# A change to a kernel

A Trainium2 kernel in Tile for eight cores. Each change is traced through the code before it is run; then its result is given, and at the end why.

## The inputs

From the reference program:

~~~python
kernel_name = 'mk_flamingo_gated_d1_seqx_r4_a3a7af'
~~~

The reference program's inputs, by name, type and shape, before any split over the cores:

~~~text
x: bfloat16 [16, 256, 256]
ctx_1024: bfloat16 [16, 256, 256]
g_xattn: bfloat16 [1]
g_ffn: bfloat16 [1]
L0_xattn_wq: bfloat16 [256, 256]
L0_xattn_wk: bfloat16 [256, 256]
L0_xattn_wv: bfloat16 [256, 256]
L0_ffn_Wg: bfloat16 [8, 256]
L0_ffn_W1: bfloat16 [8, 704, 256]
L0_ffn_W2: bfloat16 [8, 704, 256]
L0_ffn_W3: bfloat16 [8, 256, 704]
~~~

## The kernel

This version passes the check below.

~~~python
import concourse.bass as bass
from concourse import mybir
from concourse.dve_ops import TENSOR_MUL_SAT, TENSOR_SCALAR_MUL_SAT
from concourse.libnrt import ArmIdentity, fabric_of
F32 = mybir.dt.float32
BF = mybir.dt.bfloat16
FH = mybir.dt.float16
I32 = mybir.dt.int32
U32 = mybir.dt.uint32
AF = mybir.ActivationFunctionType
ALU = mybir.AluOpType
AX = mybir.AxisListType
ET = mybir.EngineType
GROUPS = [list(range(8))]
BIG = 3.0e38
def input_shard_spec():
    ax = ("core_a", "core_b", "hbm")
    return {
        "x": (ax, None, None),
        "ctx_1024": (ax, None, None),
        "L0_ffn_W1": (ax, None, None),
        "L0_ffn_W2": (ax, None, None),
        "L0_ffn_W3": (ax, None, None),
    }
def chip_arms():
    arms = {}
    for k in range(128):
        a = ArmIdentity(k, n=128)
        arms[a.logical] = a
    return arms
def kernel(tc, ins, outs):
    nc = tc.nc
    x_d, c_d = ins["x"], ins["ctx_1024"]
    w1_d, w2_d, w3_d = ins["L0_ffn_W1"], ins["L0_ffn_W2"], ins["L0_ffn_W3"]
    out_d = outs[0]
    V, A, G, T, SP = nc.vector, nc.scalar, nc.gpsimd, nc.tensor, nc.sync
    arms, fab = chip_arms(), fabric_of(None)
    def root_of(arm):
        t = arms[arm.logical - arm.logical % 8].pa
        return t, fab.reachable_engines(arm.pa.rid, arm.pa.se_id, t.rid, t.se_id)
    with tc.sbuf_pool(name="sb", bufs=1) as sb, tc.psum_pool(name="ps", bufs=1) as pp:
        def tl(name, shape, dt, **kw):
            return sb.tile(shape, dt, name=name, **kw)
        bank = [pp.tile([128, 512], F32, name=f"bank{i}") for i in range(8)]
        def bv(i, dt=F32):
            return bank[i][:] if dt == F32 else bank[i][:].bitcast(dt)
        cyc = [0, 1, 2, 3, 4, 5]
        def nxt():
            i = cyc.pop(0)
            cyc.append(i)
            return i
        with tc.manual_schedule(engines={ET.PE, ET.Activation, ET.DVE, ET.Pool}):
            wc = tl("wc", [128, 11, 256], BF, tag="r3")
            w3 = tl("w3", [128, 2, 704], BF, tag="r0")
            gx = tl("gx", [128, 2], BF)
            wg = tl("wg", [8, 256], BF)
            def warm(n, i=None):
                for _ in range(n):
                    T.matmul(bv(7)[:, 64:512] if i is None else bv(i), lhsT=zz[:, 0:128], rhs=zz[:, 0:448 if i is None else 512], start=True, stop=True)
            wqk = tl("wqk", [128, 3, 2, 256], BF, tag="r2")
            xb = tl("xb", [128, 2, 2, 256], BF)
            cb = tl("cb", [128, 2, 2, 256], BF)
            for i, nm in ((0, "L0_xattn_wq"), (1, "L0_xattn_wk")):
                (SP, A)[i].dma_start(out=wqk[:, i, :, :], in_=ins[nm][:, :].rearrange("(t p) h -> p t h", p=128))
            SP.dma_start(out=cb[:].rearrange("p b j d -> p b (j d)"), in_=c_d[:, :, :].rearrange("b (p j) d -> p b (j d)", j=2))
            A.dma_start(out=xb[:].rearrange("p b j d -> p b (j d)"), in_=x_d[:, :, :].rearrange("b (p j) d -> p b (j d)", j=2))
            SP.dma_start(out=wc[:, 1:6, :], in_=w1_d[0, 0:640, :].rearrange("(p j) d -> p j d", j=5))
            A.dma_start(out=wqk[:, 2, :, :], in_=ins["L0_xattn_wv"][:, :].rearrange("(t p) h -> p t h", p=128))
            SP.dma_start(out=wc[:, 6:11, :], in_=w2_d[0, 0:640, :].rearrange("(p j) d -> p j d", j=5))
            SP.dma_start(out=w3[:], in_=w3_d[0, :, :].rearrange("(t p) h -> p t h", p=128))
            cs, xs = [cb[:, b] for b in range(2)], [xb[:, b] for b in range(2)]
            idb = tl("idb", [128, 128], BF)
            idh = tl("idh", [128, 128], FH)
            ones = tl("ones", [128, 128], BF)
            tri = tl("tri", [128, 128], BF)
            io256 = tl("io256", [128, 256], BF)
            io512 = tl("io512", [128, 512], FH)
            io8 = tl("io8", [128, 8], F32)
            iof = tl("iof", [128, 512], F32, tag="q1")
            zz = tl("zz", [128, 512], BF)
            mh = tl("mh", [128, 4], F32)
            z8 = tl("z8", [128, 8], F32)
            ci = tl("ci", [128, 4], I32)
            wT = tl("wT", [128, 22, 128], BF)
            w3T = tl("w3T", [128, 6, 2, 128], BF)
            WT1 = tl("WT1", [128, 8, 1536], BF)
            WT2 = tl("WT2", [128, 8, 1280], BF)
            W3 = tl("W3", [128, 8, 1536], BF)
            ev = tl("ev", [128, 8, 2, 2, 256], BF)
            V.memset(zz[:], 0.0)
            V.memset(mh[:], -0.5)
            V.memset(z8[:], 0.0)
            for i, v in enumerate((1, 2, 256, 768)):
                V.memset(ci[:, i:i + 1], v)
            dum = tl("dum", [128, 2], F32)
            A.activation(out=dum[:], in_=mh[:, 0:2], func=AF.Tanh)
            G.memset(ones[:], 1.0)
            G.affine_select(out=idb[:], in_=ones[:], compare_op=ALU.is_equal, fill=0.0, base=0,
                            pattern=[[1, 128]], channel_multiplier=-1)
            G.dma_start(out=wg[:], in_=ins["L0_ffn_Wg"][:, :])
            G.dma_start(out=wc[0:64, 0, :], in_=w1_d[0, 640:704, :])
            G.dma_start(out=wc[64:128, 0, :], in_=w2_d[0, 640:704, :])
            G.memset(w3T[64:128, 5, :, :], 0.0)
            G.dma_start(out=gx[:, 0:1], in_=ins["g_xattn"][:].unsqueeze(0).broadcast_to([128, 1]))
            G.dma_start(out=gx[:, 1:2], in_=ins["g_ffn"][:].unsqueeze(0).broadcast_to([128, 1]))
            G.tensor_copy(out=idh[:], in_=idb[:])
            G.affine_select(out=tri[:], in_=ones[:], compare_op=ALU.is_ge, fill=0.0, base=0,
                            pattern=[[1, 128]], channel_multiplier=-1)
            for i in range(6):
                T.matmul(bv(i), lhsT=zz[:, 0:128], rhs=zz[:], start=True, stop=True)
            why = "a group has 256 tokens and 512 pairs"
            _, cr = nc.values_load_multi_w_load_instructions(
                ci[0:1, 0:4], engines=(ET.Activation, ET.DVE, ET.PE), min_val=1, max_val=768, skip_runtime_bounds_check_because=why)
            c1, c2, c256, c768 = cr
            gs = tl("gs", [8, 1], F32)
            wgc = tl("wgc", [8, 256], BF)
            wgf = tl("wgf", [8, 256], F32)
            wgh = tl("wgh", [8, 2, 256], BF)
            wgT = tl("wgT", [128, 2, 2, 8], BF)
            A.activation(out=wgc[:], in_=wg[:], func=AF.Identity, scale=-1.0 / 256, accum_out=gs[:])
            A.activation(out=wgh[:, 0, :], in_=wg[:], func=AF.Identity, bias=gs[:])
            th = tl("th", [128, 2], F32)
            G.tensor_scalar(out=wgf[:], in0=wg[:], scalar1=gs[:], scalar2=None, op0=ALU.add)
            G.tensor_tensor(out=wgh[:, 1, :], in0=wgf[:], in1=wgh[:, 0, :], op=ALU.subtract)
            wcoll = tc.collective(replica_groups=GROUPS, shared_outs=[WT1[:], WT2[:], W3[:]], sems=3, stream="w")
            wcc = wcoll.__enter__()
            def w_tr(blocks, p):
                for i, (t, j) in enumerate(blocks):
                    T.transpose(p[:, i * 128:(i + 1) * 128], wc[:, j, t * 128:(t + 1) * 128], idb[:])
            def w_out(eng, o0, n, p):
                eng(out=wT[:, o0:o0 + n, :].rearrange("p j q -> p (j q)"), in_=p[:, 0:n * 128])
            wqkT = tl("wqkT", [128, 3, 2, 256], BF, tag="r1")
            cx = [tl(f"cx{b}", [128, 2, 2, 2, 128], BF) for b in range(2)]
            def tr_qkv(i, p):
                for ht in range(2):
                    for dt in range(2):
                        T.transpose(p[:, ht * 256 + dt * 128: ht * 256 + dt * 128 + 128],
                                    wqk[:, i, dt, ht * 128:(ht + 1) * 128], idb[:])
            def tr_cx(b, p):
                for w, src in enumerate((cs[b], xs[b])):
                    for dt in range(2):
                        for j in range(2):
                            o = ((w * 2 + dt) * 2 + j) * 128
                            T.transpose(p[:, o:o + 128], src[:, j, dt * 128:(dt + 1) * 128], idb[:])
            def cx_out(b, w, p):
                A.copy(out=cx[b][:, w, :, :, :].rearrange("p t j q -> p (t j q)"), in_=p[:, w * 512:w * 512 + 512])
            for i in (1, 0):
                tr_qkv(i, bv(2, BF)[:, i * 512:(i + 1) * 512])
            V.tensor_copy(out=wqkT[:, 0:2, :, :].rearrange("p i a b -> p (i a b)"), in_=bv(2, BF))
            warm(1, 6)
            tr_cx(0, bv(3, BF))
            cx_out(0, 0, bv(3, BF))
            cx_out(0, 1, bv(3, BF))
            warm(1, 7)
            pm = [bv(m)[:, 0:256] for m in (1, 2)]
            for m in range(2):
                for k in range(2):
                    T.matmul(pm[m], lhsT=wqkT[:, 1, k, m * 128:(m + 1) * 128], rhs=wqkT[:, 0, k, :], start=k == 0, stop=k == 1)
            tr_cx(1, bv(4, BF))
            tr_qkv(2, bv(5, BF)[:, 0:512])
            for hl in range(2):
                for dt in range(2):
                    T.transpose(bv(3, BF)[:, (hl * 2 + dt) * 8:(hl * 2 + dt) * 8 + 8], wgh[:, hl, dt * 128:(dt + 1) * 128], idb[0:8, 0:8])
            for t in range(2):
                w_tr([(t, j) for j in range(1, 6)], bv(7 - t, BF))
            w_tr([(0, 0), (1, 0)], bv(5, BF)[:, 512:768])
            st = tl("st", [128, 4, 6], F32)
            mv = tl("mv", [128, 4, 2], F32)
            rs = tl("rs", [128, 4], F32)
            ms = tl("ms", [128, 2], F32)
            Mh = tl("Mh", [128, 2, 2, 256], BF, tag="q0")
            def x_stat(*qs):
                for q in qs:
                    V.bn_stats(out=st[:, q, :], in_=xs[q // 2][:, q % 2, :])
            def x_agg(b):
                for q in (b * 2, b * 2 + 1):
                    V.bn_aggr(out=mv[:, q, :], in_=st[:, q, :])
            def x_rs(b):
                r = rs[:, b * 2:b * 2 + 2]
                V.tensor_scalar(out=r, in0=mv[:, b * 2:b * 2 + 2, 1], scalar1=1e-5, scalar2=None, op0=ALU.add)
                G.tensor_tensor(out=r, in0=r, in1=mh[:, 0:2], op=ALU.pow)
            for m in range(2):
                V.tensor_reduce(out=ms[:, m:m + 1], in_=pm[m], axis=AX.X, op=ALU.add)
            V.tensor_scalar(out=ms[:], in0=ms[:], scalar1=-1.0 / 256, scalar2=None, op0=ALU.mult)
            for m in range(2):
                A.activation(out=Mh[:, 0, m, :], in_=pm[m], func=AF.Identity, bias=ms[:, m:m + 1])
            for m in range(2):
                V.scalar_tensor_tensor(out=Mh[:, 1, m, :], in0=pm[m], scalar=ms[:, m:m + 1],
                                       in1=Mh[:, 0, m, :], op0=ALU.add, op1=ALU.subtract)
            V.tensor_copy(out=wgT[:].rearrange("p a b c -> p (a b c)"), in_=bv(3, BF)[:, 0:32])
            cx_out(1, 0, bv(4, BF))
            A.copy(out=wqkT[:, 2, :, :].rearrange("p a b -> p (a b)"), in_=bv(5, BF)[:, 0:512])
            w_out(V.tensor_copy, 2, 5, bv(7, BF))
            w_out(V.tensor_copy, 7, 5, bv(6, BF))
            w_out(A.copy, 0, 2, bv(5, BF)[:, 512:768])
            winc1 = wcc.remote_dma_broadcast_einops(
                WT1[:], wT[:, 0:12, :].rearrange("p j q -> p (j q)"), remote_sem=wcc.sems[0], repeat="R p f -> S p R f")
            GW = [tl(f"GW{b}", [128, 2, 2, 256], BF) for b in range(2)]
            vv = [tl(f"vv{b}", [128, 2, 256], FH) for b in range(2)]
            Pt = [tl(f"P{b}", [128, 2, 256], FH) for b in range(2)]
            nb = [tl(f"nb{b}", [128, 2], F32) for b in range(2)]
            sm = [tl(f"sm{b}", [128, 2], F32) for b in range(2)]
            wu = tl("wu", [128, 2, 16], BF)
            vw = [tl(f"vw{b}", [128, 2, 2, 8], FH) for b in range(2)]
            pGv = [bv(i).rearrange("p (m d) -> p m d", m=2) for i in (0, 5)]
            pv = [bv(4 - b) for b in range(2)]
            plv = [[bv(1)[:, 0:256], bv(2)[:, 0:256]], [bv(0)[:, 0:256], bv(1)[:, 0:256]]]
            pu = bv(6)[:, 128:144]
            def gw_mm(b):
                for m in range(2):
                    n = 0
                    for hl in range(2):
                        for k in range(2):
                            T.matmul(pGv[b][:, m, :], lhsT=Mh[:, hl, k, m * 128:(m + 1) * 128],
                                     rhs=cx[b][:, 0, k, :, :].rearrange("p j q -> p (j q)"), start=n == 0, stop=n == 3)
                            n += 1
            def gw_hi(b):
                A.copy(out=GW[b][:, 0, :, :], in_=pGv[b])
            def gw_lo(b):
                V.tensor_tensor(out=GW[b][:, 1, :, :], in0=pGv[b], in1=GW[b][:, 0, :, :], op=ALU.subtract)
            def logits(b, hl):
                for j in range(2):
                    for k in range(2):
                        T.matmul(plv[b][j], lhsT=cx[b][:, 1, k, j, :], rhs=GW[b][:, hl, k, :], start=hl + k == 0, stop=hl + k == 2)
            def s_red(b, j):
                V.tensor_reduce(out=nb[b][:, j:j + 1], in_=plv[b][j], axis=AX.X, op=ALU.max)
            def s_exp(b, j):
                V.scalar_tensor_tensor(out=nb[b][:, j:j + 1], in0=nb[b][:, j:j + 1], scalar=-1.0,
                                       in1=rs[:, b * 2 + j:b * 2 + j + 1], op0=ALU.mult, op1=ALU.mult)
                A.activation(out=Pt[b][:, j, :], in_=plv[b][j], func=AF.Exp, bias=nb[b][:, j:j + 1],
                             scale=rs[:, b * 2 + j:b * 2 + j + 1], accum_out=sm[b][:, j:j + 1])
            def vw_evac(b):
                ps = bv(6 + b)
                V.tensor_copy(out=vw[b][:, 0, :, :].rearrange("p j e -> p (j e)"), in_=ps[:, 0:16])
                V.tensor_tensor(out=vw[b][:, 1, :, :].rearrange("p j e -> p (j e)"), in0=ps[:, 0:16],
                                in1=vw[b][:, 0, :, :].rearrange("p j e -> p (j e)"), op=ALU.subtract)
            def pv_mm(b):
                for j in range(2):
                    for k in range(2):
                        T.matmul(pv[b][:, j * 256:(j + 1) * 256], lhsT=cx[b][:, 0, k, j, :], rhs=wqk[:, 2, k, :], start=k == 0, stop=k == 1)
            def vv_out(b):
                A.copy(out=vv[b][:].rearrange("p j d -> p (j d)"), in_=pv[b])
            def vw_mm(b):
                ps = bv(6 + b)
                for j in range(2):
                    n = 0
                    for k in range(2):
                        for hl in range(2):
                            T.matmul(ps[:, j * 8:j * 8 + 8], lhsT=cx[b][:, 0, k, j, :], rhs=wu[:, hl, k * 8:k * 8 + 8], start=n == 0, stop=n == 3)
                            n += 1
            gw_mm(0)
            gw_hi(0)
            x_stat(0)
            gw_mm(1)
            gw_hi(1)
            gw_lo(0)
            logits(0, 0)
            logits(0, 1)
            x_stat(1)
            x_agg(0)
            x_rs(0)
            s_red(0, 0)
            s_red(0, 1)
            G.iota(iof[:], pattern=[[1, 512]], base=1, channel_multiplier=0,
                   allow_small_or_imprecise_dtypes=True)
            G.tensor_scalar(out=io8[:], in0=iof[:, 0:8], scalar1=-1.0, scalar2=None, op0=ALU.add)
            G.tensor_copy(out=io256[:], in_=iof[:, 0:256])
            G.tensor_copy(out=io512[:], in_=iof[:])
            cx_out(1, 1, bv(4, BF))
            A.activation(out=th[:], in_=gx[:], func=AF.Tanh)
            for m in range(2):
                n = 0
                for k in range(2):
                    for hl in range(2):
                        T.matmul(pu[:, m * 8:m * 8 + 8], lhsT=wqkT[:, 2, k, m * 128:(m + 1) * 128], rhs=wgT[:, hl, k, :],
                                 start=n == 0, stop=n == 3)
                        n += 1
            V.tensor_copy(out=wu[:, 0, :], in_=pu)
            V.tensor_tensor(out=wu[:, 1, :], in0=pu, in1=wu[:, 0, :], op=ALU.subtract)
            w_tr([(0, j) for j in range(6, 11)], bv(3, BF))
            w_out(A.copy, 12, 5, bv(3, BF))
            w_tr([(1, j) for j in range(6, 11)], bv(7, BF))
            s_exp(0, 0)
            s_exp(0, 1)
            w_out(A.copy, 17, 5, bv(7, BF))
            winc2 = wcc.remote_dma_broadcast_einops(
                WT2[:], wT[:, 12:22, :].rearrange("p j q -> p (j q)"), remote_sem=wcc.sems[1], repeat="R p f -> S p R f")
            gw_lo(1)
            pv_mm(0)
            vw_mm(0)
            logits(1, 0)
            logits(1, 1)
            w3p, w3q = bv(3, BF), bv(7, BF)[:, 512:1024]
            def w3_tr(js):
                for j in js:
                    for dt in range(2):
                        o = (j * 2 + dt) * 128
                        if j < 4:
                            T.transpose(w3p[:, o:o + 128], w3[:, dt, 0:640].rearrange("p (q j) -> p j q", j=5)[:, j, :], idb[:])
                        elif j == 4:
                            T.transpose(w3q[:, o - 1024:o - 896], w3[:, dt, 0:640].rearrange("p (q j) -> p j q", j=5)[:, j, :], idb[:])
                        else:
                            T.transpose(w3q[0:64, o - 1024:o - 896], w3[:, dt, 640:704], idb[:])
            def w3_out(a, n, eng):
                if a < 4:
                    eng(out=w3T[:, a:a + n, :, :].rearrange("p j t q -> p (j t q)"), in_=w3p[:, a * 256:(a + n) * 256])
                else:
                    eng(out=w3T[:, 4, :, :].rearrange("p t q -> p (t q)"), in_=w3q[:, 0:256])
                    eng(out=w3T[0:64, 5, :, :].rearrange("p t q -> p (t q)"), in_=w3q[0:64, 256:512])
            def w3_send():
                wi = wcc.remote_dma_broadcast_einops(
                    W3[:], w3T[:].rearrange("p j t q -> p (j t q)"), remote_sem=wcc.sems[2], repeat="R p f -> S p R f")
                wcc.wait_inc(wcc.sems[0], winc1, acquire=[WT1[:]])
                wcc.wait_inc(wcc.sems[1], winc2, acquire=[WT2[:]])
                wcc.wait_inc(wcc.sems[2], wi, acquire=[W3[:]])
                wcoll.__exit__(None, None, None)
            PT = [tl(f"PT{b}", [128, 2, 2, 128], FH) for b in range(2)]
            x1 = [tl(f"x1_{b}", [128, 2, 256], F32) for b in range(2)]
            xtb = [tl(f"xtb{b}", [128, 2, 256], BF) for b in range(2)]
            S = [tl(f"S{b}", [128, 2, 8, 256], BF) for b in range(2)]
            rank = [tl(f"rank{b}", [128, 24], F32) for b in range(2)]
            oh = [tl(f"oh{b}", [128, 2, 2, 8], BF) for b in range(2)]
            wts = [tl(f"wts{b}", [128, 2, 2], F32) for b in range(2)]
            po_ = [None, None]
            mx8 = [tl(f"mx8{b}", [128, 2, 8], F32) for b in range(2)]
            ix8 = [tl(f"ix8{b}", [128, 2, 8], U32) for b in range(2)]
            msk = [tl(f"msk{b}", [128, 2, 8], BF) for b in range(2)]
            posm = [tl(f"posm{b}", [128, 2, 8], F32) for b in range(2)]
            st2 = [tl(f"st2{b}", [128, 2, 6], F32) for b in range(2)]
            mv2 = [tl(f"mv2{b}", [128, 2, 2], F32) for b in range(2)]
            rs2 = [tl(f"rs2{b}", [128, 2], F32) for b in range(2)]
            nbm = [tl(f"nbm{b}", [128, 2], F32) for b in range(2)]
            nbi = [tl(f"nbi{b}", [128, 2, 8], I32) for b in range(2)]
            bas = [tl(f"bas{b}", [128, 8], F32) for b in range(2)]
            def st_scale(b, j):
                V.reciprocal(out=sm[b][:, j:j + 1], in_=sm[b][:, j:j + 1])
                V.tensor_scalar(out=Pt[b][:, j, :], in0=Pt[b][:, j, :], scalar1=sm[b][:, j:j + 1], scalar2=th[:, 0:1],
                                op0=ALU.mult, op1=ALU.mult)
            pPT = [[bv(2, FH)[:, 0:256], bv(5, FH)[:, 0:256]], [bv(2, FH)[:, 0:256], bv(2, FH)[:, 256:512]]]
            def st_tr(b, j):
                for kt in range(2):
                    T.transpose(pPT[b][j][:, kt * 128:kt * 128 + 128], Pt[b][:, j, kt * 128:(kt + 1) * 128], idh[:])
            def st_pt(b, j, eng):
                eng(out=PT[b][:, j, :, :].rearrange("p a c -> p (a c)"), in_=pPT[b][j])
            def st_pv(b):
                po = bv((4, 5)[b]).rearrange("p (j d) -> p j d", j=2)
                po_[b] = po
                ps = bv(6 + b)
                for j in range(2):
                    o = ps[:, 16 + j * 8:24 + j * 8]
                    n = 0
                    for k in range(2):
                        for hl in range(2):
                            T.matmul(o, lhsT=cx[b][:, 1, k, j, :], rhs=wgT[:, hl, k, :], start=n == 0, stop=False)
                            n += 1
                    for kt in range(2):
                        for hl in range(2):
                            n += 1
                            T.matmul(o, lhsT=PT[b][:, j, kt, :], rhs=vw[b][:, hl, kt, :], start=False, stop=n == 8)
            def st_pvo(b):
                po = po_[b]
                for j in range(2):
                    T.matmul(po[:, j, :], lhsT=idb[:], rhs=xs[b][:, j, :], start=True, stop=False)
                    for kt in range(2):
                        T.matmul(po[:, j, :], lhsT=PT[b][:, j, kt, :], rhs=vv[b][:, kt, :], start=False, stop=kt == 1)
            def st_top(b):
                ps = bv(6 + b)
                for j in range(2):
                    V.max(out=mx8[b][:, j, :], in_=ps[:, 16 + j * 8:24 + j * 8])
                for j in range(2):
                    V.max_index(out=ix8[b][:, j, :], in_max=mx8[b][:, j, :], in_values=ps[:, 16 + j * 8:24 + j * 8])
            def st_oh(b):
                V.tensor_tensor(out=oh[b][:], in0=io8[:].unsqueeze(1).unsqueeze(1).broadcast_to([128, 2, 2, 8]),
                                in1=ix8[b][:, :, 0:2].unsqueeze(3).broadcast_to([128, 2, 2, 8]), op=ALU.is_equal)
                V.tensor_tensor(out=msk[b][:], in0=oh[b][:, :, 0, :], in1=oh[b][:, :, 1, :], op=ALU.add)
            def st_rank(b):
                ps = bv(6 + b)
                T.matmul(ps[:, 32:40], lhsT=tri[:], rhs=msk[b][:, 0, :], start=True, stop=True)
                T.matmul(ps[:, 40:48], lhsT=tri[:], rhs=msk[b][:, 1, :], start=True, stop=False)
                T.matmul(ps[:, 40:48], lhsT=ones[:], rhs=msk[b][:, 0, :], start=False, stop=True)
                for j in range(2):
                    T.matmul(ps[:, 48:56], lhsT=ones[:], rhs=msk[b][:, j, :], start=j == 0, stop=j == 1)
            def st_stat(b):
                for j in range(2):
                    V.bn_stats(out=st2[b][:, j, :], in_=po_[b][:, j, :])
            def st_agg(b):
                for j in range(2):
                    V.bn_aggr(out=mv2[b][:, j, :], in_=st2[b][:, j, :])
                V.tensor_scalar(out=rs2[b][:], in0=mv2[b][:, :, 1], scalar1=1e-5, scalar2=None, op0=ALU.add)
                G.tensor_tensor(out=rs2[b][:], in0=rs2[b][:], in1=mh[:, 0:2], op=ALU.pow)
            def st_pos(b):
                ps = bv(6 + b)
                V.tensor_tensor(out=posm[b][:], in0=ps[:, 32:48].rearrange("p (j e) -> p j e", j=2), in1=msk[b][:], op=ALU.mult)
                V.tensor_scalar(out=nbi[b][:, 0, :], in0=ps[:, 48:56], scalar1=1.0, scalar2=None, op0=ALU.max)
            def st_rcopy(b):
                A.copy(out=rank[b][:], in_=bv(6 + b)[:, 32:56])
            def st_nbm(b):
                V.scalar_tensor_tensor(out=nbm[b][:], in0=mv2[b][:, :, 0], scalar=-1.0, in1=rs2[b][:], op0=ALU.mult, op1=ALU.mult)
            def st_xtb(b, js=(0, 1)):
                for j in js:
                    if b == 0 and j == 0:
                        V.tensor_scalar(out=xtb[b][:, j, :], in0=po_[b][:, j, :], scalar1=rs2[b][:, j:j + 1], scalar2=nbm[b][:, j:j + 1],
                                        op0=ALU.mult, op1=ALU.add)
                        continue
                    A.activation(out=xtb[b][:, j, :], in_=po_[b][:, j, :], func=AF.Identity, bias=nbm[b][:, j:j + 1], scale=rs2[b][:, j:j + 1])
            def st_x1(b):
                A.copy(out=x1[b][:], in_=po_[b])
            def st_bas(b):
                cnt = rank[b][:, 16:24]
                V.tensor_tensor_scan(out=bas[b][:], data0=cnt, data1=z8[:], initial=0.0, op0=ALU.add, op1=ALU.add)
                V.tensor_tensor(out=bas[b][:], in0=bas[b][:], in1=cnt, op=ALU.subtract)
                V.tensor_copy(out=nbi[b][:, 1, :], in_=bas[b][:])
                V.scalar_tensor_tensor(out=wts[b][:], in0=mx8[b][:, :, 0:2], scalar=th[:, 1:2],
                                       in1=rs2[b][:].unsqueeze(2).broadcast_to([128, 2, 2]), op0=ALU.mult, op1=ALU.mult)
            def st_S(b, eng, es):
                for e in es:
                    for j in range(2):
                        eng.tensor_scalar(out=S[b][:, j, e, :], in0=io256[:], scalar1=posm[b][:, j, e:e + 1], scalar2=None, op0=ALU.is_equal)
            def load_regs(b, row, engines, lo, hi):
                r = []
                for i in range(2):
                    _, q = nc.values_load_multi_w_load_instructions(
                        nbi[b][0:1, row, i * 4:i * 4 + 4], engines=engines, min_val=lo, max_val=hi, skip_runtime_bounds_check_because=why)
                    r += list(q)
                return r
            def set_shapes(b, en):
                n = load_regs(b, 0, (en.engine,), 1, 256)
                for i in (0, 4):
                    if en is T:
                        T.move_shape([T.shape_register(b * 8 + i + q) for q in range(4)],
                                     [[(c1, n[i + q]), (c1, c1), (c1, c1), (c1, c1)] for q in range(4)])
                    else:
                        en.move_shape([en.shape_register(b * 16 + i + q) for q in range(4)],
                                      [[(c1, n[i + q]), (c256, c2), (c1, c1), (c1, c1)] for q in range(4)])
                        en.move_shape([en.shape_register(b * 16 + 8 + i + q) for q in range(4)],
                                      [[(c1, n[i + q]), (c768, c2), (c1, c1), (c1, c1)] for q in range(4)])
            hp = [tl(f"h{e}", [128, 6, 3, 256], BF, tag=f"r{e}") for e in range(4)]
            hs = [hp[e // 3][:, :, e % 3, :] for e in range(12)]
            yT = [tl(f"yT{b}", [128, 2, 768], BF) for b in range(2)]
            Sw = [tl(f"Sw{b}", [128, 2, 2, 512], BF, tag="Sw") for b in range(2)]
            swT = [tl(f"swT{b}", [128, 4, 2, 128], BF, tag=f"q{b}") for b in range(2)]
            yv = [tl(f"yv{b}", [128, 4, 256], BF) for b in range(2)]
            pos = [tl(f"pos{b}", [128, 2, 2], F32) for b in range(2)]
            tmp = tl("tmp", [128, 2, 2, 8], F32)
            xgs = {}
            def gather(g, e, bk=None, full=False):
                Rn = T.shape_register(g * 8 + e)
                p = bv(nxt() if bk is None else bk).rearrange("p (t n) -> p t n", t=2)
                for dt in range(2):
                    for j in range(2):
                        T.matmul(p[:, dt, :].shape_from_register(Rn), lhsT=xtb[g][:, j, dt * 128:(dt + 1) * 128],
                                 rhs=S[g][:, j, e, :].shape_from_register(Rn), start=j == 0, stop=j == 1)
                xg = tl("xg", [128, 2, 256], BF, tag="xg", bufs=8)
                R = A.shape_register(g * 16 + e)
                if full:
                    A.copy(out=xg[:], in_=p)
                else:
                    A.activation(out=xg[:].shape_from_register(R), in_=p.shape_from_register(R), func=AF.Copy)
                xgs[g, e] = xg
            def ffn_m(g, e, up):
                Rn = T.shape_register(g * 8 + e)
                xg = xgs[g, e]
                h = hs[(g * 8 + e) % 12]
                for pr in range(3):
                    p = bv(nxt()).rearrange("p (q n) -> p q n", q=2)
                    for q in range(2):
                        i = pr * 2 + q
                        for k in range(2):
                            if i == 5:
                                lw = WT1[:, e, k * 128 + 64 * up:k * 128 + 64 * up + 128]
                            elif up:
                                lw = WT2[:, e, (k * 5 + i) * 128:(k * 5 + i + 1) * 128]
                            else:
                                lw = WT1[:, e, (2 + k * 5 + i) * 128:(3 + k * 5 + i) * 128]
                            T.matmul(p[:, q, :].shape_from_register(Rn), lhsT=lw, rhs=xg[:, k, :].shape_from_register(Rn), start=k == 0, stop=k == 1)
                    hv = h[:, pr * 2:pr * 2 + 2, 0:256]
                    if up:
                        R2 = V.shape_register(g * 16 + 8 + e)
                        V.custom_op(TENSOR_MUL_SAT, out=hv.shape_from_register(R2), in0=p.shape_from_register(V.shape_register(g * 16 + e)),
                                    in1=hv.shape_from_register(R2), s0=BIG, s1=-BIG)
                    else:
                        A.activation(out=hv.shape_from_register(A.shape_register(g * 16 + 8 + e)),
                                     in_=p.shape_from_register(A.shape_register(g * 16 + e)), func=AF.Silu)
            def gate(g, e):
                ffn_m(g, e, 0)
            def up(g, e):
                ffn_m(g, e, 1)
            ysem = tc.alloc_semaphore("ysem")
            def ffn_b(g, es, base):
                for e in es:
                    Rn = T.shape_register(g * 8 + e)
                    Wv = W3[:, e, :].rearrange("p (j t q) -> p j t q", t=2, q=128)
                    i = nxt()
                    p = bv(i).rearrange("p (t n) -> p t n", t=2)
                    for dt in range(2):
                        for blk in range(6):
                            T.matmul(p[:, dt, :].shape_from_register(Rn), lhsT=Wv[:, blk, dt, :],
                                     rhs=hs[(g * 8 + e) % 12][:, blk, 0:256].shape_from_register(Rn), start=blk == 0, stop=blk == 5)
                    with tc.tile_critical(name="y_out", done={(ysem, 1): [bank[i], yT[g]]}):
                        V.custom_op(TENSOR_SCALAR_MUL_SAT, out=yT[g][:, :, bass.ds(base[e], 256)].shape_from_register(V.shape_register(g * 16 + 8 + e)),
                                    in0=p.shape_from_register(V.shape_register(g * 16 + e)),
                                    s0=1.0, s1=1.0, imm2=BIG).then_inc(ysem, 1)
            def sw_pos(g):
                t = rank[g][:, 0:16].rearrange("p (j e) -> p j e", j=2)
                V.tensor_tensor(out=t, in0=t, in1=bas[g][:].unsqueeze(1).broadcast_to([128, 2, 8]), op=ALU.add)
                V.tensor_tensor(out=tmp[:], in0=t.unsqueeze(2).broadcast_to([128, 2, 2, 8]), in1=oh[g][:], op=ALU.mult)
                V.tensor_reduce(out=pos[g][:], in_=tmp[:], axis=AX.X, op=ALU.add)
            def sw_build(g, j):
                for k in range(2):
                    V.tensor_scalar(out=Sw[g][:, k, j, :], in0=io512[:], scalar1=pos[g][:, j, k:k + 1], scalar2=wts[g][:, j, k:k + 1],
                                    op0=ALU.is_equal, op1=ALU.mult)
            def sw_tr(g, engs):
                for hf in range(2):
                    p = bv(nxt())
                    for s in range(2):
                        for j in range(2):
                            c = (s * 2 + j) * 128
                            for k in range(2):
                                T.matmul(p[:, c:c + 128], lhsT=Sw[g][:, k, j, (hf * 2 + s) * 128:(hf * 2 + s + 1) * 128], rhs=idb[:],
                                         start=k == 0, stop=k == 1)
                    engs[hf](out=swT[g][:, hf * 2:hf * 2 + 2, :, :].rearrange("p a b c -> p (a b c)"), in_=p)
            def y_tr(g):
                for hf in range(2):
                    p = bv(nxt(), BF)[:, 0:512]
                    for s in range(2):
                        for dt in range(2):
                            T.transpose(p[:, (s * 2 + dt) * 128:(s * 2 + dt + 1) * 128],
                                        yT[g][:, dt, (hf * 2 + s) * 128:(hf * 2 + s + 1) * 128], idb[:])
                    (A.copy if hf == 0 else V.tensor_copy)(out=yv[g][:, hf * 2:hf * 2 + 2, :].rearrange("p a b -> p (a b)"), in_=p)
            def combine(g, j):
                po = bv(nxt())[:, 0:256]
                for s in range(4):
                    T.matmul(po, lhsT=swT[g][:, s, j, :], rhs=yv[g][:, s, :], start=s == 0, stop=s == 3)
                res = tl(f"res{g}_{j}", [128, 256], BF)
                V.tensor_tensor(out=res[:], in0=po, in1=x1[g][:, j, :], op=ALU.add)
                return res
            ov = out_d[:, :, :].rearrange("(r b) (p j) d -> b j p r d", b=2, j=2)
            def send(g, pieces):
                res = [combine(g, j) for j in range(2)]
                for arm in tc.SwitchCoreId([ET.Pool], n=128):
                    r = arm.logical % 8
                    t, m = root_of(arm)
                    for j, p0, p1, sem in pieces:
                        cc.remote_dma(ev[p0:p1, r, g, j, :], res[j][p0:p1, :], remote_sem=cc.sems[sem],
                                      pid=t.pnc, routing_id=t.rid, dma_engine_mask=m)
                    if r == 0:
                        tot = sum(bin(root_of(arms[arm.logical + q])[1]).count("1") for q in range(8))
                        for j, p0, p1, sem in pieces:
                            cc.wait_inc(cc.sems[sem], tot, acquire=[ev[p0:p1, :, g, j, :]])
                for j, p0, p1, sem in pieces:
                    SP.dma_start(out=ov[g, j][p0:p1], in_=ev[p0:p1, :, g, j, :])
            st_scale(0, 0)
            st_tr(0, 0)
            st_pt(0, 0, A.copy)
            st_scale(0, 1)
            w3_tr(range(0, 4))
            st_tr(0, 1)
            st_pt(0, 1, A.copy)
            vv_out(0)
            vw_mm(1)
            vw_evac(0)
            w3_tr((4, 5))
            w3_out(0, 2, A.copy)
            w3_out(2, 2, A.copy)
            w3_out(4, 2, A.copy)
            w3_send()
            x_stat(2, 3)
            x_agg(1)
            x_rs(1)
            s_red(1, 0)
            s_red(1, 1)
            st_pv(0)
            st_top(0)
            s_exp(1, 0)
            s_exp(1, 1)
            A.activation(out=dum[:], in_=th[:], func=AF.Silu)
            st_pvo(0)
            st_oh(0)
            st_rank(0)
            st_stat(0)
            st_agg(0)
            vw_evac(1)
            pv_mm(1)
            warm(4)
            st_pos(0)
            st_S(0, V, (0,))
            st_S(0, G, (4,))
            set_shapes(0, T)
            st_nbm(0)
            st_xtb(0)
            st_S(0, V, (1,))
            st_rcopy(0)
            set_shapes(0, A)
            V.reciprocal(out=sm[1][:], in_=sm[1][:])
            for j in range(2):
                V.tensor_scalar(out=Pt[1][:, j, :], in0=Pt[1][:, j, :], scalar1=sm[1][:, j:j + 1], scalar2=th[:, 0:1], op0=ALU.mult, op1=ALU.mult)
            st_S(0, V, (2,))
            st_S(0, G, (5, 6))
            warm(2)
            gather(0, 0, 6)
            gather(0, 1, 5)
            cyc[:] = [1, 0, 6, 2, 3]
            gate(0, 0)
            vv_out(1)
            for j in range(2):
                st_tr(1, j)
            V.tensor_copy(out=PT[1][:].rearrange("p j a c -> p (j a c)"), in_=bv(2, FH)[:, 0:512])
            st_S(0, V, (3,))
            gather(0, 2)
            st_pv(1)
            st_top(1)
            st_pvo(1)
            st_oh(1)
            set_shapes(0, V)
            st_stat(1)
            st_agg(1)
            st_S(0, G, (7,))
            st_rank(1)
            gate(0, 1)
            gather(0, 3)
            st_x1(0)
            cyc.append(4)
            st_pos(1)
            st_S(1, G, (0, 1, 2, 4, 5, 6, 7))
            G.memset(ev[:].rearrange("p a b c d -> p (a b c d)").bitcast(F32), 0.0)
            up(0, 0)
            st_nbm(1)
            st_rcopy(1)
            gate(0, 2)
            gather(0, 4)
            cyc.append(7)
            st_xtb(1)
            up(0, 1)
            gate(0, 3)
            gather(0, 5)
            up(0, 2)
            st_x1(1)
            cyc.append(5)
            gate(0, 4)
            gather(0, 6)
            st_bas(0)
            up(0, 3)
            gate(0, 5)
            gather(0, 7)
            up(0, 4)
            gate(0, 6)
            up(0, 5)
            gate(0, 7)
            up(0, 6)
            set_shapes(1, T)
            set_shapes(1, A)
            gather(1, 0)
            up(0, 7)
            gather(1, 1)
            set_shapes(1, V)
            gate(1, 0)
            gate(1, 1)
            gather(1, 2)
            up(1, 0)
            st_S(1, V, (3,))
            gate(1, 2)
            up(1, 1)
            gather(1, 3)
            up(1, 2)
            gate(1, 3)
            gather(1, 4)
            up(1, 3)
            base = load_regs(0, 1, (ET.DVE,), 0, 512)
            ffn_b(0, (0, 1), base)
            sw_pos(0)
            ffn_b(0, (2, 3), base)
            sw_build(0, 0)
            gate(1, 4)
            gather(1, 5)
            ffn_b(0, (4, 5), base)
            sw_build(0, 1)
            gate(1, 5)
            gather(1, 6)
            ffn_b(0, (6, 7), base)
            st_bas(1)
            up(1, 4)
            sw_tr(0, (A.copy, A.copy))
            sw_pos(1)
            with tc.collective(replica_groups=GROUPS, shared_outs=[ev[:]], sems=6, stream="o") as cc:
                gate(1, 6)
                gather(1, 7)
                y_tr(0)
                up(1, 5)
                up(1, 6)
                send(0, ((0, 0, 128, 0), (1, 0, 128, 1)))
                gate(1, 7)
                sw_build(1, 0)
                sw_build(1, 1)
                base = load_regs(1, 1, (ET.DVE,), 0, 512)
                up(1, 7)
                ffn_b(1, (0, 1, 2, 3), base)
                sw_tr(1, (A.copy, A.copy))
                ffn_b(1, (4, 5, 6, 7), base)
                warm(3, nxt())
                y_tr(1)
                warm(2, nxt())
                send(1, ((0, 0, 64, 2), (0, 64, 128, 3), (1, 0, 64, 4), (1, 64, 128, 5)))
~~~

## The check

Each version is built for the chip and then run in the instruction-level simulator with its race detector on. The run must end, and the outputs must be finite and agree with the reference within bounds. A version can fail by a data race, a semaphore race, a deadlock, NaN or inf, wrong values, a read of memory that it has not written, or a refusal by the build. The simulator fills memory that was never written with NaN and refuses most reads of bytes that still belong to an earlier tile. Tile gives a tile its slot at its first write; tiles of one tag take their slots in the order in which the code first writes them, while other ready work may be reordered; a deadlock over slots is found when the kernel is built.

## Change 1, to the kernel above

~~~diff
--- before.py
+++ after.py
@@ -203,7 +203,7 @@
             wu = tl("wu", [128, 2, 16], BF)
             vw = [tl(f"vw{b}", [128, 2, 2, 8], FH) for b in range(2)]
             pGv = [bv(i).rearrange("p (m d) -> p m d", m=2) for i in (0, 5)]
-            pv = [bv(4 - b) for b in range(2)]
+            pv = [bv(4 + b) for b in range(2)]
             plv = [[bv(1)[:, 0:256], bv(2)[:, 0:256]], [bv(0)[:, 0:256], bv(1)[:, 0:256]]]
             pu = bv(6)[:, 128:144]
             def gw_mm(b):
@@ -290,7 +290,7 @@
             vw_mm(0)
             logits(1, 0)
             logits(1, 1)
-            w3p, w3q = bv(3, BF), bv(7, BF)[:, 512:1024]
+            w3p, w3q = bv(3, BF), bv(0, BF)[:, 0:512]
             def w3_tr(js):
                 for j in js:
                     for dt in range(2):
@@ -336,7 +336,7 @@
                 V.reciprocal(out=sm[b][:, j:j + 1], in_=sm[b][:, j:j + 1])
                 V.tensor_scalar(out=Pt[b][:, j, :], in0=Pt[b][:, j, :], scalar1=sm[b][:, j:j + 1], scalar2=th[:, 0:1],
                                 op0=ALU.mult, op1=ALU.mult)
-            pPT = [[bv(2, FH)[:, 0:256], bv(5, FH)[:, 0:256]], [bv(2, FH)[:, 0:256], bv(2, FH)[:, 256:512]]]
+            pPT = [[bv(2, FH)[:, 0:256], bv(2, FH)[:, 256:512]], [bv(2, FH)[:, 0:256], bv(2, FH)[:, 256:512]]]
             def st_tr(b, j):
                 for kt in range(2):
                     T.transpose(pPT[b][j][:, kt * 128:kt * 128 + 128], Pt[b][:, j, kt * 128:(kt + 1) * 128], idh[:])
@@ -558,112 +558,109 @@
             st_pt(0, 1, A.copy)
             vv_out(0)
             vw_mm(1)
+            pv_mm(1)
             vw_evac(0)
-            w3_tr((4, 5))
-            w3_out(0, 2, A.copy)
-            w3_out(2, 2, A.copy)
-            w3_out(4, 2, A.copy)
-            w3_send()
-            x_stat(2, 3)
-            x_agg(1)
-            x_rs(1)
             s_red(1, 0)
             s_red(1, 1)
+            s_exp(1, 0)
+            s_exp(1, 1)
+            vv_out(1)
+            vw_evac(1)
+            w3_out(0, 2, V.tensor_copy)
+            w3_out(2, 2, V.tensor_copy)
+            A.activation(out=dum[:], in_=th[:], func=AF.Silu)
             st_pv(0)
             st_top(0)
-            s_exp(1, 0)
-            s_exp(1, 1)
-            A.activation(out=dum[:], in_=th[:], func=AF.Silu)
             st_pvo(0)
-            st_oh(0)
-            st_rank(0)
+            st_scale(1, 0)
+            w3_tr((4, 5))
             st_stat(0)
             st_agg(0)
-            vw_evac(1)
-            pv_mm(1)
-            warm(4)
+            st_oh(0)
+            warm(3, 1)
+            st_rank(0)
             st_pos(0)
-            st_S(0, V, (0,))
-            st_S(0, G, (4,))
+            st_tr(1, 0)
+            st_scale(1, 1)
             set_shapes(0, T)
+            st_tr(1, 1)
             st_nbm(0)
             st_xtb(0)
+            st_S(0, V, (0,))
+            st_S(0, G, (5,))
+            V.tensor_copy(out=PT[1][:].rearrange("p j a c -> p (j a c)"), in_=bv(2, FH)[:, 0:512])
             st_S(0, V, (1,))
             st_rcopy(0)
             set_shapes(0, A)
-            V.reciprocal(out=sm[1][:], in_=sm[1][:])
-            for j in range(2):
-                V.tensor_scalar(out=Pt[1][:, j, :], in0=Pt[1][:, j, :], scalar1=sm[1][:, j:j + 1], scalar2=th[:, 0:1], op0=ALU.mult, op1=ALU.mult)
-            st_S(0, V, (2,))
-            st_S(0, G, (5, 6))
-            warm(2)
+            warm(2, 1)
             gather(0, 0, 6)
-            gather(0, 1, 5)
+            gather(0, 1, 3)
+            st_pv(1)
+            w3_out(4, 2, A.copy)
+            w3_send()
             cyc[:] = [1, 0, 6, 2, 3]
             gate(0, 0)
-            vv_out(1)
-            for j in range(2):
-                st_tr(1, j)
-            V.tensor_copy(out=PT[1][:].rearrange("p j a c -> p (j a c)"), in_=bv(2, FH)[:, 0:512])
-            st_S(0, V, (3,))
-            gather(0, 2)
-            st_pv(1)
+            st_pvo(1)
+            st_S(0, V, (2,))
             st_top(1)
-            st_pvo(1)
-            st_oh(1)
-            set_shapes(0, V)
             st_stat(1)
             st_agg(1)
-            st_S(0, G, (7,))
+            st_oh(1)
+            st_S(0, V, (3,))
+            st_S(0, G, (6, 7))
             st_rank(1)
+            st_S(0, V, (4,))
+            st_pos(1)
+            st_S(1, V, (0, 1))
+            gather(0, 2)
             gate(0, 1)
+            set_shapes(0, V)
+            st_nbm(1)
+            st_xtb(1)
+            st_rcopy(1)
             gather(0, 3)
-            st_x1(0)
-            cyc.append(4)
-            st_pos(1)
-            st_S(1, G, (0, 1, 2, 4, 5, 6, 7))
-            G.memset(ev[:].rearrange("p a b c d -> p (a b c d)").bitcast(F32), 0.0)
-            up(0, 0)
-            st_nbm(1)
-            st_rcopy(1)
             gate(0, 2)
             gather(0, 4)
             cyc.append(7)
-            st_xtb(1)
-            up(0, 1)
+            st_x1(0)
+            cyc.append(4)
             gate(0, 3)
             gather(0, 5)
-            up(0, 2)
+            gate(0, 4)
+            gather(0, 6)
+            gate(0, 5)
+            gather(0, 7)
             st_x1(1)
             cyc.append(5)
-            gate(0, 4)
-            gather(0, 6)
+            st_S(1, G, (4, 5, 6, 7))
+            st_S(1, V, (2, 3))
             st_bas(0)
-            up(0, 3)
-            gate(0, 5)
-            gather(0, 7)
-            up(0, 4)
             gate(0, 6)
-            up(0, 5)
-            gate(0, 7)
-            up(0, 6)
             set_shapes(1, T)
             set_shapes(1, A)
+            up(0, 0)
+            G.memset(ev[:].rearrange("p a b c d -> p (a b c d)").bitcast(F32), 0.0)
+            gate(0, 7)
+            up(0, 1)
             gather(1, 0)
-            up(0, 7)
+            up(0, 2)
+            gate(1, 0)
+            up(0, 3)
             gather(1, 1)
-            set_shapes(1, V)
-            gate(1, 0)
+            up(0, 4)
             gate(1, 1)
             gather(1, 2)
+            up(0, 5)
+            set_shapes(1, V)
+            gate(1, 2)
+            up(0, 6)
+            gather(1, 3)
+            up(0, 7)
+            gate(1, 3)
             up(1, 0)
-            st_S(1, V, (3,))
-            gate(1, 2)
+            gather(1, 4)
             up(1, 1)
-            gather(1, 3)
             up(1, 2)
-            gate(1, 3)
-            gather(1, 4)
             up(1, 3)
             base = load_regs(0, 1, (ET.DVE,), 0, 512)
             ffn_b(0, (0, 1), base)
~~~

### Trace

**Step 1. The diff, hunk by hunk.**
- Hunk 1: `pv = [bv(4 + b) ...]` moves `pv[1]` from bank 3 to bank 5. `pv[0]` stays in bank 4.
- Hunk 2: `w3q` moves from the upper half of bank 7 to `bv(0, BF)[:, 0:512]`, which is bytes 0 to 1023 of bank 0.
- Hunk 3: `pPT[0][1]` moves from bank 5 to bank 2, columns 256:512 of fp16.
- Hunk 4: the main sequence is reordered. `pv_mm(1)`, `vv_out(1)`, `s_exp(1, *)` and `st_scale(1, *)` come earlier, while `w3_tr((4, 5))`, `w3_out` and `w3_send()` come later. The group 0 and group 1 one-hot tiles `S` are split differently between V and G. `gather(0, 1)` goes to bank 3, `warm` goes to bank 1, and the gate/up order changes. Three lines, `x_stat(2, 3)`, `x_agg(1)` and `x_rs(1)`, carry a minus sign.

**Step 2. `pv[1]` in bank 5.** Does `pv_mm(1)` overwrite something still needed? Bank 5 held `pGv[1]`, read by `gw_hi(1)` and by `gw_lo(1)`, and both are written before `pv_mm(0)`. Bank 5 also held `tr_qkv(2, ...)` and `w_tr([(0, 0), (1, 0)], ...)`, which were evacuated before `gw_mm(1)`. The new `vv_out(1)` reads bank 5 before `st_pvo(1)` puts `po_[1]` there. The fp32 range is 2 x 256 columns, exactly 2 KiB. Bank 5 enters `cyc` only after `st_x1(1)`. The move is sound.

**Step 3. `pPT[0][1]` in bank 2.** Bank 2 carried `plv[0][1]`, fp32 columns 0:256, bytes 0 to 1023. The two fp16 halves are bytes 0 to 511 and 512 to 1023. The last reader of `plv[0][1]` is `s_exp(0, 1)`, written before `st_tr(0, 0)`. `st_pt(0, 0, A.copy)` and `st_pt(0, 1, A.copy)` empty both halves before `st_tr(1, 0)`. The accesses are tile accesses on `bank[2]`, so the framework orders them per bank. The transposes accumulate nothing, so clearing written-bits is harmless here.

**Step 4. `w3q` in bank 0.** Bank 0 held `plv[1][0]`, written by `logits(1, 0)` and `logits(1, 1)`. Its readers `s_red(1, 0)` and `s_exp(1, 0)` now precede `w3_tr((4, 5))`. For j = 4, dt = 0 the offset is o = 1024, giving columns 0:128; for j = 5, dt = 1, o = 1408, giving 384:512. All of this fits in 512. Between the transposes and `w3_out(4, 2, A.copy)` the PE writes banks 1, 2, 6, 3 and 7 only, and `gate(0, 0)` takes banks 1, 0, 6 afterwards. The upper partitions of `w3T[64:128, 5]` still come from `G.memset`. `w3_send()` follows all three `w3_out` calls. Closed.

**Step 5. Banks 3, 6 and 7 in the new order.** `w3p` in bank 3 is read by the two V copies before `gather(0, 1, 3)`. Bank 6 is read by `st_top(0)`, `st_pos(0)` and `st_rcopy(0)` before `gather(0, 0, 6)`. Bank 7's last reader is `st_rcopy(1)`, before `cyc.append(7)`. `warm(3, 1)` overwrites bank 1 after `s_exp(1, 1)` has read `plv[1][1]`. Nothing is lost.

**Step 6. Slots and shape registers.** `xg` has eight slots. Gathers (0,0) to (0,7) fill them; `gather(1, 0)` reuses the slot of (0,0), whose last reader `up(0, 0)` is written earlier. `gather(1, 1)` follows `up(0, 1)`, a middle one, `gather(1, 2)`, follows `up(0, 2)`, and `gather(1, 4)` follows `up(0, 4)`. No cycle arises. `hp[0]` under tag `r0` is first written in `gate(0, 0)`, after the last read of `w3` in `w3_tr((4, 5))`; `r2` follows `pv_mm(1)`, the last reader of `wqk`. `gate(1, 3)` uses h slot 11, while slot 0 is reused only at `gate(1, 4)`, after `ffn_b(0, (0, 1), base)`. `set_shapes(0, V)` precedes `up(0, 0)`, and `set_shapes(1, V)` precedes `up(1, 0)`.

**Step 7. One-hot coverage.** Group 0: V builds 0, 1, 2, 3, 4 and G builds 5, 6, 7. Group 1: V builds 0, 1, 2, 3 and G builds 4 to 7. Every expert is built once, before its gather: `S(0, 4)` precedes `gather(0, 4)`, and `S(1, 0)` and `S(1, 1)` precede `gather(1, 0)`.

**Step 8. The three minus lines.** Where does `x_rs(1)` reappear? After the plus line `pv_mm(1)` stand `vw_evac(0)`, `s_red(1, 0)` and `s_red(1, 1)` as context, then the plus line `s_exp(1, 0)`. No plus line names `x_stat`, `x_agg` or `x_rs`. Hunks 1 to 3 keep equal line counts, and none of them adds such a call. The last hunk header shrinks from 112 to 109 lines, so it offers no sign of an addition elsewhere. The calls remaining in the code are `x_stat(0)`, `x_stat(1)`, `x_agg(0)` and `x_rs(0)`.

Who writes `rs`? Only `x_rs(b)`, with `r = rs[:, b * 2:b * 2 + 2]`. With b = 0 alone, columns 0 and 1 are written. Columns 2 and 3 have no writer.

Who reads them? `s_exp(1, 0)` has `in1=rs[:, b * 2 + j:b * 2 + j + 1]`, column 2, then passes the same column as `scale` of the Exp; `s_exp(1, 1)` reads column 3. `rs` is a tile of its own name and its slot is already live from `x_rs(0)`, so no reallocation supplies values. The bytes are never-written fill, NaN.

**Step 9. How far it reaches.** The first such read is the `V.scalar_tensor_tensor` of `s_exp(1, 0)`. It would put NaN into `nb[1]`, then into `Pt[1]` and `sm[1]`, and through `st_pv(1)` into the routing of group 1. The instruction is unconditional and lies ahead of every collective transfer that depends on group 1, so every schedule meets it. Whether the stop is reported at the read or at the resulting NaN is the only open point.

**Step 10. Weighing.** The bank moves, slot order and register loads hold up. The certain fault is the missing per-token scale of batch 1: `s_exp(1, 0)` reads `rs[:, 2:3]`, which nothing writes. The root is a read of unwritten memory, met before any derived NaN reaches an output, so that class is forecast first, with NaN as the nearest alternative.

Verdict before the run: it reads memory that it has not written, or goes out of bounds (chance of passing: 2 in 100).

### Result

The version read memory that it had not written, or went out of bounds.

~~~text
concourse.bass_interp.WorkerFailure: Worker process crashed during simulation: 2 (exit code 1), 3 (exit code 1), 4 (exit code 1), 5 (exit code 1), 6 (exit code 1), 7 (exit code 1), 8 (exit code 1)
Worker 2 raised RuntimeError: Attempt to read data for sbuf tensor rs_250 (id: 43) accessed memory that's uninitialized
(The other workers' errors are in this exception's `raised`, and on stderr.)
~~~

## Trying a fix

Step 8 found it. Worker 2's message names `rs_250` (id 43), the tile whose columns 2 and 3 only `x_rs(1)` fills. A repair must supply all three dropped calls, with `x_rs(1)` before `s_exp(1, 0)`; their original place, just ahead of `s_red(1, 0)`, suffices.

~~~diff
--- before.py
+++ after.py
@@ -561,4 +561,7 @@
             pv_mm(1)
             vw_evac(0)
+            x_stat(2, 3)
+            x_agg(1)
+            x_rs(1)
             s_red(1, 0)
             s_red(1, 1)
~~~

The restored calls fill `st` and `mv` rows 2 and 3, then `rs` columns 2 and 3, before both `s_exp(1, *)` calls read them. They add no tile and touch no bank, and the Pool `pow` waits only for earlier work. The remaining risk is a fault in the moved banks or collective order that the early stop hid; the bank readers, `xg` slots and shape registers all check out in order. Chance of passing: 91 in 100.

The patched version passed the check.

The pass confirms that the missing calls were the fault. With them back, the bank moves and the new order passed together; no hunk was tested alone, and the patched version was not run on a chip. The patch cures: `rs` columns 2 and 3 are computed before use. It takes back only the three dropped lines, putting their Vector work ahead of `s_red(1, 0)`. They could also stand just before `s_exp(1, 0)`.

## Why change 1 failed

The rule is that every byte be written before a Vector instruction reads it; it comes from the stated check. Before the change, `x_stat(2, 3)`, `x_agg(1)` and `x_rs(1)`, ahead of `s_exp(1, 0)`, protected the reads. By the code, a chip would be harmed as well: batch 1's softmax would be scaled by leftover bytes (not run).

The trace in hindsight. Step 8 decided it, by searching the plus lines for the removed calls and matching the columns written against the columns read. The result settles the doubt left open in step 9: the simulator stopped at the read itself, before a NaN was reported. That run stopped there, so it did not test the bank and coverage conclusions of steps 2 to 7. The patched version keeps those moves and passed, which agrees with them taken together.

To carry over. When a change reorders a long list of calls, pair every removed call with its re-added copy. For one without a copy, find which bytes it alone wrote, a whole tile or a slice of one, and who still reads them.
